# A change to a kernel

A Trainium2 kernel in raw Bass. Each change is traced through the code before it is run; then its result is given, and at the end why.

## The inputs

From the reference program:

~~~python
kernel_name = 'mk_gnn_resnorm_d1_gnn_r8_35aaa1'
_drawn_inputs = setup_inputs
def setup_inputs(seed: int=0):
    np.random.seed(seed)
    _w = jnp.asarray
    def _rec_inputs():
        import jax
        import jax.numpy as jnp
        _gk = jax.random.key(seed)
        x = -0.0005121 + 1.001 * jax.random.normal(jax.random.fold_in(_gk, 1), (6250, 64), jnp.float32)
        src = jax.random.randint(jax.random.fold_in(_gk, 2), (200000,), 0, 6250, jnp.int32)
        dst = jax.random.randint(jax.random.fold_in(_gk, 3), (200000,), 0, 6250, jnp.int32)
        _o = jnp.argsort(dst, stable=True)
        src = src[_o]
        dst = dst[_o]
        edge_attr_64 = -9.77346e-05 + 0.999888 * jax.random.normal(jax.random.fold_in(_gk, 12), (200000, 64), jnp.float32)
        return (x, src, dst, edge_attr_64)
    x, src, dst, edge_attr_64 = _rec_inputs()
    def _L0_gnn_setup():
        import jax, jax.numpy as jnp
        import numpy as np
        N_NODES = 6250
        N_EDGES = 100000
        D_EDGE = 64
        D_NODE = 64
        D_IN = 2 * D_EDGE + D_NODE
        D_HID = 256
        D_OUT = 64
        key = jax.random.key(seed)
        ks = jax.random.split(key, 6)
        node_feat = jax.random.normal(ks[0], (N_NODES, D_NODE), dtype=jnp.float32)
        edge_feat = jax.random.normal(ks[1], (N_EDGES, D_EDGE), dtype=jnp.float32)
        senders = jax.random.randint(ks[2], (N_EDGES,), 0, N_NODES, dtype=jnp.int32)
        receivers = jax.random.randint(ks[3], (N_EDGES,), 0, N_NODES, dtype=jnp.int32)
        W1 = jax.random.normal(ks[4], (D_IN, D_HID), dtype=jnp.float32) * (1.0 / np.sqrt(D_IN))
        b1 = jnp.zeros((D_HID,), dtype=jnp.float32)
        W2 = jax.random.normal(ks[5], (D_HID, D_OUT), dtype=jnp.float32) * (1.0 / np.sqrt(D_HID))
        b2 = jnp.zeros((D_OUT,), dtype=jnp.float32)
        return {'node_feat': node_feat, 'edge_feat': edge_feat, 'senders': senders, 'receivers': receivers, 'W1': W1, 'b1': b1, 'W2': W2, 'b2': b2}
    _L0_gnn_all = _L0_gnn_setup()
    _L0_gnn_in = {k: v for k, v in _L0_gnn_all.items() if k in ('W1', 'b1', 'W2', 'b2')}
    del _L0_gnn_all
    return {'x': x, 'src': src, 'dst': dst, 'edge_attr_64': edge_attr_64, 'L0_gnn_W1': _L0_gnn_in['W1'], 'L0_gnn_b1': _L0_gnn_in['b1'], 'L0_gnn_W2': _L0_gnn_in['W2'], 'L0_gnn_b2': _L0_gnn_in['b2']}
def setup_inputs(seed=0):
    import zlib
    import numpy as np
    out = dict(_drawn_inputs(seed))
    spreads = {'L0_gnn_b1': (0.0, 0.355), 'L0_gnn_b2': (0.0, 0.281)}
    factors = {}
    for name, (base, spread) in spreads.items():
        noise = np.random.default_rng([zlib.crc32(name.encode()), seed]).standard_normal(out[name].shape)
        drawn = base * np.exp(spread * noise) if base else spread * noise
        out[name] = jnp.asarray(drawn.astype(out[name].dtype))
    for name, factor in factors.items():
        out[name] = (out[name] * factor).astype(out[name].dtype)
    return out
~~~

## The kernel

This version passes the check below. Parts that the changes do not touch are left out, as marked.

~~~python
from contextlib import ExitStack
import concourse.bass as bass
from concourse import mybir
from concourse.alu_op_type import AluOpType as ALU
N_NODES = 6250
N_EDGES = 200000
D = 64
D_HID = 256
P = 128
EPS = 1e-05
COLS = 16
QUAD = 4
QUADS = COLS // QUAD
CHUNK = P * COLS
N_CHUNKS = -(-N_EDGES // CHUNK)
LAST_EDGES = N_EDGES - (N_CHUNKS - 1) * CHUNK
LAST_PARTS = LAST_EDGES // COLS
PAD = CHUNK - LAST_EDGES
PAIRS = N_CHUNKS // 2
assert N_CHUNKS % 2 == 0 and LAST_EDGES % COLS == 0 and PAD <= LAST_EDGES
OUT_TABLES = 4
TABLE_ROWS = 6400
SPARE = N_NODES
ZERO_TIMES = 5
assert TABLE_ROWS >= N_NODES + P and TABLE_ROWS % P == 0
NT = N_NODES // P
N_TILES = NT + 1
REST = N_NODES - NT * P
GT = 4
assert NT % (2 * GT) == 0
SHARE = 5
SHARE_FROM = COLS - SHARE
GROUP_BLOCKS = 7
GROUP_NODES = GROUP_BLOCKS * P
NODE_GROUPS = -(-N_NODES // GROUP_NODES)
UNITS = 6
SHARE_CHUNKS = N_CHUNKS - 2 - NODE_GROUPS * UNITS
SHARE_PAIRS = SHARE_CHUNKS // 2
UNIT_TILES = SHARE_CHUNKS // UNITS
SLOT_W = 3 * D + 2
OH_BUFS = 3
assert SHARE_CHUNKS % 2 == 0 and SHARE_CHUNKS % UNITS == 0 and UNIT_TILES % OH_BUFS == 0
assert NODE_GROUPS * GROUP_NODES <= TABLE_ROWS
ALL_TABLES = OUT_TABLES + 1
POW = 60
def build(nc, x, src, dst, edges, w1, b1, w2, b2, consts, out):
# ... lines 47 to 49 left out
    ACT = mybir.ActivationFunctionType
    AX = mybir.AxisListType
    fp16 = mybir.dt.float16
    out_tab = nc.dram_tensor("out_tables", (ALL_TABLES * TABLE_ROWS, D), fp32, kind="Internal").ap()
    slot_tab = nc.dram_tensor("slot_tiles", (NODE_GROUPS, P, SHARE_CHUNKS * SLOT_W), bf16, kind="Internal").ap()
    in_tab = nc.dram_tensor("in_table", (TABLE_ROWS, D), fp32, kind="Internal").ap()
    with ExitStack() as ctx:
        def sb(name, shape, dt=fp32):
            return ctx.enter_context(nc.sbuf_tensor(name, shape, dt))
        def ps(name, shape):
            return ctx.enter_context(nc.psum_tensor(name, shape, fp32))
        def sem(name):
            return ctx.enter_context(nc.semaphore(name))
# ... lines 63 to 110 left out
        with ExitStack() as early:
            def sb_early(name, shape, dt=fp32):
                return early.enter_context(nc.sbuf_tensor(name, shape, dt))
# ... lines 114 to 121 left out
            node_hi_i = sb_early("node_hi_i", [P, SHARE_CHUNKS, SHARE], i32)
        with ExitStack() as middle:
            def sb_middle(name, shape, dt=fp32):
                return middle.enter_context(nc.sbuf_tensor(name, shape, dt))
            to_slot = [sb_middle(f"to_slot{b}", [P, SHARE, GROUP_NODES], bf16) for b in range(2)]
            slots_out = [sb_middle(f"slots_out{b}", [P, NODE_GROUPS, SLOT_W], bf16) for b in range(2)]
            slots_in = [sb_middle(f"slots_in{b}", [P, UNIT_TILES, SLOT_W], bf16) for b in range(2)]
            to_node = [sb_middle(f"to_node{k}", [P, GROUP_NODES], bf16) for k in range(OH_BUFS)]
            slot_rel = [sb_middle(f"slot_rel{b}", [P, UNIT_TILES]) for b in range(2)]
            group_sum = sb_middle("group_sum", [P, GROUP_BLOCKS, D])
        with ExitStack() as late:
            def sb_late(name, shape, dt=fp32):
                return late.enter_context(nc.sbuf_tensor(name, shape, dt))
            tabs = [sb_late(f"tabs{b}", [P, ALL_TABLES, GT * D]) for b in range(2)]
            xT = [sb_late(f"xT{b}", [D, GT * P]) for b in range(2)]
            y = sb_late("y", [P, GT, D])
            y_sum = sb_late("y_sum", [P, GT, D])
            hid = sb_late("hid", [P, 2, GT * P])
        room = sb("room", [P, 12200])
        w1io = sb("w1io", [P, D_HID])
        w1x = sb("w1x", [D, D_HID])
        w2s = sb("w2s", [P, 2, 2 * D])
        b1s = sb("b1s", [P, 2])
        b2s = sb("b2s", [P, D])
        xs = sb("xs", [P, N_TILES, D])
        bank = [ps(f"bank{n}", [P, 512]) for n in range(8)]
        ps_nodes = bank[0]
        ps_pay = bank[1]
        ps_win = bank[2]
        ps_winT = bank[3][0:D, 0:P]
        ps_share = bank[4:8]
        s_cst = sem("s_cst")
        s_row = [sem(f"s_row{n}") for n in range(2)]
        s_w = sem("s_w")
        s_x = sem("s_x")
        s_xz = sem("s_xz")
        s_one = sem("s_one")
        s_zero = sem("s_zero")
        s_pad = sem("s_pad")
        s_pre = sem("s_pre")
        s_tp = sem("s_tp")
        s_te = sem("s_te")
        s_b = sem("s_b")
        s_f = [sem(f"s_f{n}") for n in range(2)]
        s_lo_rows = sem("s_lo_rows")
        s_hi_rows = sem("s_hi_rows")
        s_feat = [sem(f"s_feat{b}") for b in range(2)]
        s_hi = sem("s_hi")
        s_rest = sem("s_rest")
        s_mid = sem("s_mid")
        s_lo = sem("s_lo")
        s_nodes = sem("s_nodes")
        s_same = sem("s_same")
        s_hot = sem("s_hot")
        s_rel = sem("s_rel")
        s_pay = sem("s_pay")
        s_quad = sem("s_quad")
        s_ev = sem("s_ev")
        s_wsum = sem("s_wsum")
        s_wT = sem("s_wT")
        s_wadd = sem("s_wadd")
        s_rep = sem("s_rep")
        s_tgt = sem("s_tgt")
        s_free = sem("s_free")
        s_tab = [sem(f"s_tab{k}") for k in range(OUT_TABLES)]
        s_in = sem("s_in")
        s_inl = sem("s_inl")
        s_in_ready = sem("s_in_ready")
        s_inT = sem("s_inT")
        s_ranks = sem("s_ranks")
        s_nodes_in = sem("s_nodes_in")
        s_to_slot = sem("s_to_slot")
        s_slot = sem("s_slot")
        s_slot_ev = sem("s_slot_ev")
        s_slot_out = [sem(f"s_slot_out{b}") for b in range(2)]
        s_slot_in = [sem(f"s_slot_in{b}") for b in range(2)]
        s_slot_rel = sem("s_slot_rel")
        s_to_node = sem("s_to_node")
        s_tile = sem("s_tile")
        s_sums = sem("s_sums")
        s_flush = sem("s_flush")
        s_share_out = sem("s_share_out")
        s_tail = sem("s_tail")
        s_ina = sem("s_ina")
        s_agg = sem("s_agg")
        GROUPS = NT // GT
        x_out = [sb(f"x_out{b}", [P, GT, 2 * D]) for b in range(2)]
        stats = sb("stats", [P, GT, 6])
        mv = sb("mv", [P, GT, 2])
        var_eps = sb("var_eps", [P, GT])
        minus_half = sb("minus_half", [P, GT])
        in_now = sb("in_now", [P, D])
        rstd = sb("rstd", [P, GT])
        s_load = [sem(f"s_load{b}") for b in range(2)]
        s_sum = sem("s_sum")
        s_xg = sem("s_xg")
        s_nt = sem("s_nt")
        s_cat = sem("s_cat")
        s_h = sem("s_h")
        s_relu = sem("s_relu")
        s_o = sem("s_o")
        s_y = sem("s_y")
        s_yb = sem("s_yb")
        s_st = sem("s_st")
        s_ag = sem("s_ag")
        s_mv = sem("s_mv")
        s_rs = sem("s_rs")
        s_ln = sem("s_ln")
        s_out = sem("s_out")
        PRE_FLAG = 24
        W_LOADS = 5
        block = ctx.enter_context(nc.Block())
        class Mode:
            def __init__(self, n, cols=COLS, window=False, share=False, sums=False, only=0):
                self.n, self.cols, self.window, self.share, self.sums, self.only = n, cols, window, share, sums, only
                self.quads = [(QUAD * q, min(QUAD, cols - QUAD * q)) for q in range(-(-cols // QUAD))]
        SHARING = Mode(0, SHARE_FROM, window=True, share=True)
        SUMMING = Mode(0, window=True, sums=True)
        PLAIN = Mode(0, window=True)
        BY_DST = Mode(1)
        SHARE_BY_SRC = Mode(0, only=SHARE_FROM)
        SHARE_QUADS = len(SHARING.quads)
        assert SHARE_QUADS % 2 == 1
        def quad_no(c, mode):
            return SHARE_QUADS * c if mode is SHARING else QUADS * c - (QUADS - SHARE_QUADS) * SHARE_CHUNKS
        def quad_buf(q, b, mode):
            return (b + q) % 2 if mode is SHARING else q % 2
        def main_loop(e, pair, before_group=None, after_group=None):
            with e.Fori(0, SHARE_PAIRS) as i:
                pair(i, SHARING, None)
            with e.Fori(0, NODE_GROUPS) as g:
                if before_group:
                    before_group(g)
                with e.Fori(0, UNITS // 2) as k:
                    pair(g * (UNITS // 2) + k + SHARE_PAIRS, SUMMING, (g, k))
                if after_group:
                    after_group(g)
            pair(PAIRS - 1, PLAIN, None)
        row_view = [v[0:(N_CHUNKS - 1) * CHUNK].rearrange("(c k) -> c k", k=CHUNK) for v in (src, dst)]
        ROUNDS = -(-NODE_GROUPS // 2)
        PRE_RANKS = 19
        def unit_tiles(q):
            return range(UNIT_TILES * q // QUADS, UNIT_TILES * (q + 1) // QUADS)
        TB = 5
        TBATCH = [(n, a, min(a + TB, COLS)) for n in range(2) for a in range(0, COLS, TB)]
        BATCHES = len(TBATCH) // 2
        def tiles_of(t, g, lead=0):
            if isinstance(g, int) and g == GROUPS:
                return t[lead + NT * P:lead + (NT + 1) * P, :]
            return t[bass.ds(g * (GT * P) + lead, GT * P), :].rearrange("(p t) d -> p (t d)", t=GT)
        def tiles_in(g):
            return 1 if isinstance(g, int) and g == GROUPS else GT
        def tile_cols(t, g, n):
            return t[:, bass.ds(g * GT, n), :]
        def all_groups(e, group):
            with e.Fori(0, GROUPS // 2 - 1) as j:
                for b in range(2):
                    group(j, 2 * j + b, b)
            for g in range(GROUPS - 2, GROUPS + 1):
                group(g // 2, g, g % 2)
        @block.sync
        def _(e):
# ... lines 284 to 291 left out
            def load_chunks(pair, first_chunk, last_pair):
                for b in range(2):
                    c = first_chunk + b
                    e.wait_ge(s_rest, c + 1)
                    if last_pair and b == 1:
                        e.wait_ge(s_pad, 1 if first_chunk == N_CHUNKS - 2 else 2)
                        e.dma_start(feat[b][0:LAST_PARTS, :, :],
                                    edges[(N_CHUNKS - 1) * CHUNK:N_EDGES, :].rearrange(
                                        "(p j) d -> p j d", j=COLS)).then_inc(s_feat[b], 16)
                    else:
                        at = (2 * pair + b) * CHUNK
                        e.dma_start(feat[b][:, :, :],
                                    edges[bass.ds(at, CHUNK), :].rearrange(
                                        "(p j) d -> p j d", j=COLS)).then_inc(s_feat[b], 16)
            def load_pair(i, mode, at):
                if mode is not SUMMING:
                    load_chunks(i, 2 * i, mode is PLAIN)
                    return
                g, k = at
# ... lines 311 to 313 left out
                for b in range(2):
                    u = UNITS * g + 2 * k + b
                    e.wait_ge(s_tile, UNIT_TILES * (u + 1) + 1)
                    e.dma_start(slots_in[b][:, :, :].rearrange("p t w -> p (t w)"),
# ... lines 318 to 321 left out
            with e.Fori(0, NODE_GROUPS) as g:
                with e.Fori(0, UNITS // 2) as k:
                    load_pair(g * (UNITS // 2) + k + SHARE_PAIRS, SUMMING, (g, k))
            load_pair(PAIRS - 1, PLAIN, None)
            e.wait_ge(s_pre, PRE_FLAG)
            again = e.value_load(flag_i[0:1, 0:1], min_val=0, max_val=1)
            with e.If(again > 0):
                with e.Fori(PAIRS, 2 * PAIRS - 1) as i:
                    load_chunks(i - PAIRS, 2 * i, False)
                load_chunks(PAIRS - 1, 2 * (2 * PAIRS - 1), True)
                with e.Fori(2 * PAIRS, 2 * PAIRS + SHARE_PAIRS) as i:
                    load_chunks(i - 2 * PAIRS, 2 * i, False)
# ... lines 334 to 336 left out
            def load_group(g, b):
                n = tiles_in(g)
                for k in range(ALL_TABLES):
                    e.dma_start(tabs[b][:, k, 0:n * D], tiles_of(out_tab, g, k * TABLE_ROWS)).then_inc(s_load[b], 16)
            def group(j, g, b):
                if not isinstance(g, int) or g + 2 <= GROUPS:
                    e.wait_ge(s_sum, g + 1)
                    load_group(g + 2, b)
                e.wait_ge(s_ln, g + 1)
                if isinstance(g, int) and g == GROUPS:
                    e.dma_start(out[NT * P:N_NODES, :], xs[0:REST, NT, :]).then_inc(s_out, 16)
                else:
                    e.dma_start(tiles_of(out, g), tile_cols(xs, g, GT).rearrange("p r d -> p (r d)")).then_inc(s_out, 16)
            e.wait_ge(s_agg, 1)
# ... lines 351 to 357 left out
        def _(e):
# ... lines 359 to 362 left out
            def clear(table, s):
                e.dma_start(table.rearrange("(p t r) d -> p t (r d)", p=P, t=ZERO_TIMES),
                            zeros[:, :, :].to_broadcast([P, ZERO_TIMES, zeros.shape[2]])).then_inc(s, 16)
# ... lines 366 to 368 left out
            def uses(k, cols):
                return len(range(k, cols, OUT_TABLES))
            def add_chunk(c, b, mode):
                e.wait_ge(s_tgt, c + 1)
                for t in range(mode.cols):
                    if t % QUAD == 0:
                        e.wait_ge(s_ev, quad_no(c, mode) + t // QUAD + 3)
                    at = bass.IndirectOffsetOnAxis(ap=target[b][:, t:t + 1], axis=0)
                    if mode.window:
                        k, turn = t % OUT_TABLES, t // OUT_TABLES + 1
                        if mode is SHARING:
                            before_it = uses(k, SHARE_FROM) * c + turn
                        else:
                            before_it = uses(k, COLS) * c + (
                                turn - (uses(k, COLS) - uses(k, SHARE_FROM)) * SHARE_CHUNKS)
                        e.wait_ge(s_tab[k], 16 * before_it)
                        e.nop(nofuse=True)
                        e.indirect_dma_start(out_tab, at, payload[b][:, t, :], None,
                                             element_offset=k * TABLE_ROWS * D, compute_op=ALU.add).then_inc(s_tab[k], 16)
                    else:
                        e.wait_ge(s_in, 16 * (COLS * (c - N_CHUNKS) + t + 1))
                        e.nop(nofuse=True)
                        e.indirect_dma_start(in_tab if mode is BY_DST else out_tab, at, payload[b][:, t, :], None,
                                             compute_op=ALU.add).then_inc(s_in, 16)
                    if t == QUAD - 1:
                        e.sem_inc(s_free, 1)
            def add_pair(i, mode, at):
                for b in range(2):
                    add_chunk(2 * i + b, b, mode)
# ... lines 398 to 411 left out
            def group(j, g, b):
                e.wait_ge(s_ag, g + 1)
                e.nop(nofuse=True)
                e.tensor_tensor(rstd[:, 0:tiles_in(g)], var_eps[:, 0:tiles_in(g)], minus_half[:, 0:tiles_in(g)],
                                ALU.pow).then_inc(s_rs, 1)
            all_groups(e, group)
        @block.scalar
        def _(e):
# ... lines 420 to 443 left out
            def split_hi(i, c, b):
                e.wait_ge(s_feat[b], 16 * (i + 1))
                e.wait_ge(s_quad, QUADS * c + 1)
                e.activation(parts[b][:, :, 1:1 + D], feat[b][:, :, :], ACT.Copy).then_inc(s_hi, 1)
            def split_mid(c, b):
                e.wait_ge(s_rest, c + 3)
                e.activation(parts[b][:, :, 1 + D:1 + 2 * D], rest[b][:, :, :], ACT.Copy).then_inc(s_mid, 1)
            def chunk(i, c, b, mode, ahead):
                if ahead:
                    split_hi(i + b, c + 1, 1 - b)
                if mode.share:
                    e.activation(parts[b][:, SHARE_FROM:COLS, 1 + 3 * D:1 + SLOT_W],
                                 share_nodes[:, bass.ds(c, 1), :, :].rearrange("p a k w -> p (a k) w"),
                                 ACT.Copy).then_inc(s_nodes_in, 1)
                e.wait_ge(s_free, c + 1)
                for q, (t, n) in enumerate(mode.quads):
                    e.wait_ge(s_pay, quad_no(c, mode) + q + 1)
                    quad = ps_pay[:, 0:n * (D + 1)].rearrange("p (t d) -> p t d", d=D + 1)
                    e.activation(payload[b][:, t:t + n, :], quad[:, :, 1:D + 1], ACT.Copy)
                    e.activation(weights[b][:, t:t + n], quad[:, :, 0], ACT.Copy).then_inc(s_ev, 1)
                    if ahead and q == 0:
                        split_mid(c + 1, 1 - b)
                if mode.share:
                    e.wait_ge(s_slot_out[b], 16 * (i + 1))
                    for r in range(ROUNDS):
                        e.wait_ge(s_slot, ROUNDS * c + r + 1)
                        n = min(2, NODE_GROUPS - 2 * r)
                        e.activation(slots_out[b][:, 2 * r:2 * r + n, :],
                                     ps_share[r % 2][:, 0:n * SLOT_W].rearrange("p (g w) -> p g w", w=SLOT_W),
                                     ACT.Copy).then_inc(s_slot_ev, 1)
                    e.wait_ge(s_slot_ev, ROUNDS * c + ROUNDS + 2)
                    e.dma_start(slot_tab[:, :, bass.ds(c * SLOT_W, SLOT_W)].rearrange("g p w -> p g w"),
                                slots_out[b][:, :, :]).then_inc(s_slot_out[b], 16)
            def chunk_pair(i, mode, at):
                for b in range(2):
                    chunk(i, 2 * i + b, b, mode, mode is not PLAIN or b == 0)
            def store_group(g):
                e.wait_ge(s_flush, g + 2)
                e.dma_start(out_tab[bass.ds(g * GROUP_NODES + OUT_TABLES * TABLE_ROWS, GROUP_NODES), :].rearrange(
                    "(a p) d -> p a d", p=P), group_sum[:, :, :]).then_inc(s_share_out, 16)
            def prologue(pair):
                split_hi(pair, 2 * pair, 0)
                split_mid(2 * pair, 0)
# ... lines 487 to 490 left out
            with e.If(again > 0):
# ... lines 492 to 496 left out
                for b in range(2):
                    chunk(2 * PAIRS - 1, 4 * PAIRS - 2 + b, b, BY_DST, b == 0)
                prologue(2 * PAIRS)
                with e.Fori(2 * PAIRS, 2 * PAIRS + SHARE_PAIRS - 1) as i:
                    chunk_pair(i, SHARE_BY_SRC, None)
                for b in range(2):
                    chunk(2 * PAIRS + SHARE_PAIRS - 1, 2 * (2 * PAIRS + SHARE_PAIRS - 1) + b, b, SHARE_BY_SRC, b == 0)
            e.sem_inc(s_tail, 1)
            def out_of_transposes(g, b):
                n = tiles_in(g) * P
                e.wait_ge(s_nt, g + 1)
                e.activation(aggT[D:2 * D, bass.ds(g * (GT * P), n)], bank[b][D:2 * D, 0:n], ACT.Copy)
                e.activation(xT[b][:, 0:n], bank[b][0:D, 0:n], ACT.Copy).then_inc(s_cat, 1)
            def group(j, g, b):
                n = tiles_in(g) * P
                e.wait_ge(s_o, g + 1)
                for m in range(2):
                    e.wait_ge(s_h, 2 * g + m + 1)
                    e.activation(hid[:, m, 0:n], bank[4 + m][:, 0:n], ACT.Relu,
                                 bias=b1s[:, m:m + 1]).then_inc(s_relu, 1)
                if not isinstance(g, int) or g < GROUPS:
                    out_of_transposes(g + 1, 1 - b)
            e.wait_ge(s_w, 16 * W_LOADS)
# ... lines 520 to 522 left out
        def _(e):
            steps = [0]
            def step(ins):
                steps[0] += 1
                ins.then_inc(s_pre, 1)
                e.wait_ge(s_pre, steps[0])
# ... lines 529 to 534 left out
            step(e.memset(win_at[:, :], 0))
            for s, first in ((s_wsum, 2), (s_wadd, 1), (s_rest, 2), (s_y, 2), (s_o, 1), (s_quad, QUADS + 1),
                             (s_tile, 2 * UNIT_TILES + 1), (s_slot_ev, 2), (s_flush, 1), (s_share_out, 16),
                             (s_slot_out[0], 16), (s_slot_out[1], 16)):
# ... lines 539 to 564 left out
            e.wait_ge(s_one, 6)
            share = cols_f[0][:, 0:SHARE_CHUNKS, SHARE_FROM:COLS]
            whole = [P, SHARE_CHUNKS * SHARE]
            step(e.tensor_copy(node_i[:, :, :], share))
            step(e.tensor_scalar(node_hi_i[:, :, :], node_i[:, :, :], 0x1F80, None, ALU.bitwise_and))
            e.tensor_copy(share_nodes[:, :, :, 0], node_hi_i[:, :, :])
# ... lines 571 to 606 left out
            def split_rest(c, b):
                e.wait_ge(s_hi, c + 1)
                e.tensor_tensor(rest[b][:, :, :], feat[b][:, :, :], parts[b][:, :, 1:1 + D],
                                ALU.subtract).then_inc(s_rest, 1)
            def split_lo(c, b):
                e.wait_ge(s_mid, c + 1)
                e.tensor_tensor(parts[b][:, :, 1 + 2 * D:1 + 3 * D], rest[b][:, :, :],
                                parts[b][:, :, 1 + D:1 + 2 * D], ALU.subtract).then_inc(s_lo, 1)
            def add_window(c, b, d):
                at = e.value_load(win_at[0:1, bass.ds(d, 1)], min_val=0, max_val=N_NODES)
                e.wait_ge(s_wT, c + 1)
                e.wait_ge(s_wadd, c + 2)
                e.tensor_tensor(aggT[0:D, bass.ds(at, P)], aggT[0:D, bass.ds(at, P)], ps_winT,
                                ALU.add).then_inc(s_wadd, 1)
            def tiles_to_nodes(u, b, tiles):
                for i in tiles:
                    e.wait_ge(s_tile, UNIT_TILES * u + i + 2 - OH_BUFS + 2 * UNIT_TILES)
                    e.nop(nofuse=True)
                    e.tensor_scalar(to_node[i % OH_BUFS][:, :], iota_h[:, :], slot_rel[b][:, i:i + 1], None,
                                    ALU.is_equal).then_inc(s_to_node, 1)
            def chunk(c, b, d, mode, ahead, group, u):
                if mode.window:
                    e.wait_ge(s_quad, QUADS * c + 1)
                    e.tensor_scalar(rel[b][:, :], cols_f[1][:, bass.ds(d, 1), :].rearrange("p a j -> p (a j)"),
                                    off_base[:, bass.ds(d, 1)], None, ALU.subtract).then_inc(s_rel, 1)
                for q in range(QUADS):
                    e.wait_ge(s_quad, QUADS * c + q + 4)
                    if q < len(mode.quads):
                        t, n = mode.quads[q]
                        e.wait_ge(s_nodes, quad_no(c, mode) + q + 1)
                        own = cols_f[mode.n][:, bass.ds(d, 1), t:t + n].rearrange(
                            "p a (j k) -> p (a j) k", k=1).to_broadcast([P, n, P])
                        e.tensor_tensor(same[quad_buf(q, b, mode)][:, 0:n, :],
                                        ps_nodes[:, 0:n * P].rearrange("p (j k) -> p j k", k=P),
                                        own, ALU.is_equal).then_inc(s_same, 1)
                    if mode.window:
                        if q == 0:
                            e.wait_ge(s_rel, c + 1)
                        for j in range(QUAD):
                            hot = e.tensor_scalar(onehot[q % 2][:, j, :], iota_bf[:, :],
                                                  rel[b][:, QUAD * q + j:QUAD * q + j + 1], None, ALU.is_equal)
                        hot.then_inc(s_hot, 1)
                    if mode.share and q < 3:
                        for k in range(2 * q, min(2 * q + 2, SHARE)):
                            last = e.tensor_scalar(to_slot[b][:, k, :], iota_h[:, :],
                                                   slot[:, bass.ds(c, 1), k:k + 1].rearrange("p a k -> p (a k)"),
                                                   None, ALU.is_equal)
                        if q == 2:
                            last.then_inc(s_to_slot, 1)
                    if mode.sums:
                        if q == 0:
                            e.wait_ge(s_slot_in[b], group[1])
                            e.nop(nofuse=True)
                            e.scalar_tensor_tensor(slot_rel[b][:, :], slots_in[b][:, :, 3 * D],
                                                   group_first[:, bass.ds(group[0], 1)], slots_in[b][:, :, 3 * D + 1],
                                                   ALU.subtract, ALU.add).then_inc(s_slot_rel, 1)
                            e.wait_ge(s_slot_rel, u + 1)
                        tiles_to_nodes(u, b, unit_tiles(q))
                    if ahead and q == 0:
                        split_rest(c + 1, 1 - b)
                    if mode.window and q == 1:
                        add_window(c, b, d)
                    if ahead and q == 2:
                        split_lo(c + 1, 1 - b)
                e.wait_ge(s_ev, quad_no(c, mode) + len(mode.quads) + 2)
                e.wait_ge(s_free, c + 1)
                n = mode.cols
                e.tensor_scalar(repeated[:, 0:n], weights[b][:, 0:n], unweight, 2.5, ALU.mult, ALU.is_ge).then_inc(s_rep, 1)
                e.wait_ge(s_rep, c + 1)
                first = mode.only
                ins = e.scalar_tensor_tensor(target[b][:, first:n], repeated[:, first:n], spare_row[:, 0:1],
                                             cols_f[mode.n][:, bass.ds(d, 1), first:n].rearrange("p a j -> p (a j)"),
                                             ALU.mult, ALU.max)
                if first:
                    ins = e.tensor_copy(target[b][:, 0:first], spare_row[:, 0:1].to_broadcast([P, first]))
                ins.then_inc(s_tgt, 1)
                if mode.window:
                    e.wait_ge(s_quad, QUADS * c + 9)
                    e.tensor_reduce(win_sum[b][:, :], ps_win[:, 0:3 * D].rearrange("p (k d) -> p d k", k=3),
                                    AX.X, ALU.add).then_inc(s_wsum, 1)
            def pad(c):
                e.wait_ge(s_rest, c + 1)
                e.memset(feat[1][64:P, :, :], 0.0).then_inc(s_pad, 1)
            def chunk_pair(i, mode, at, less=0):
                if mode is PLAIN:
                    pad(2 * i + 1)
                for b in range(2):
                    g, k = at or (0, 0)
                    chunk(2 * i + b, b, 2 * i + b - less, mode, mode is not PLAIN or b == 0,
                          at and (g, (UNITS // 2 * g + k + 1) * 16), UNITS * g + 2 * k + b)
            def flush(g):
                e.wait_ge(s_sums, g + 1)
                e.wait_ge(s_share_out, 16 * (g + 1))
                for k in range(4):
                    n = min(2, GROUP_BLOCKS - 2 * k)
                    last = e.tensor_reduce(group_sum[:, 2 * k:2 * k + n, :],
                                           ps_share[k][:, 0:n * 3 * D].rearrange("p (a k d) -> p a d k", k=3, d=D),
                                           AX.X, ALU.add)
                last.then_inc(s_flush, 1)
            def prologue(c):
                split_rest(c, 0)
                split_lo(c, 0)
            prologue(0)
            main_loop(e, chunk_pair, after_group=flush)
            add_window(N_CHUNKS, 0, N_CHUNKS)
            again = e.value_load(flag_i[0:1, 0:1], min_val=0, max_val=1)
            with e.If(again > 0):
                e.wait_ge(s_hi_rows, 1)
                e.tensor_scalar(part_i[:, :], rows_i[1][:, :], 0x1F80, None, ALU.bitwise_and).then_inc(s_lo_rows, 1)
                e.wait_ge(s_lo_rows, 2)
                e.tensor_tensor(rows_lo[1][:, :], rows_i[1][:, :], part_i[:, :], ALU.subtract).then_inc(s_lo_rows, 1)
                prologue(2 * PAIRS)
                with e.Fori(PAIRS, 2 * PAIRS - 1) as i:
                    chunk_pair(i, BY_DST, None, N_CHUNKS)
                pad(4 * PAIRS - 1)
                for b in range(2):
                    chunk(4 * PAIRS - 2 + b, b, N_CHUNKS - 2 + b, BY_DST, b == 0, None, 0)
                prologue(4 * PAIRS)
                with e.Fori(2 * PAIRS, 2 * PAIRS + SHARE_PAIRS - 1) as i:
                    chunk_pair(i, SHARE_BY_SRC, None, 2 * N_CHUNKS)
                for b in range(2):
                    c = 2 * (2 * PAIRS + SHARE_PAIRS - 1) + b
                    chunk(c, b, c - 2 * N_CHUNKS, SHARE_BY_SRC, b == 0, None, 0)
                e.wait_ge(s_wadd, N_CHUNKS + 3)
                with e.Fori(0, N_TILES) as i:
                    e.wait_ge(s_inT, i + 1)
                    cols = aggT[0:D, bass.ds(i * P, P)]
                    e.tensor_tensor(cols, cols, bank[0][0:D, 0:P], ALU.add).then_inc(s_ina, 1)
                e.wait_ge(s_ina, N_TILES + 1)
            e.wait_ge(s_wadd, N_CHUNKS + 3)
            e.sem_inc(s_in_ready, 1)
            e.sem_inc(s_tail, 1)
            def sum_tables(j, g, b):
                n = tiles_in(g)
                e.tensor_copy(x_out[b][:, 0:n, 0:D], tile_cols(xs, g, n)).then_inc(s_xg, 1)
                e.wait_ge(s_load[b], 16 * ALL_TABLES * (j + 1))
                e.tensor_reduce(x_out[b][:, 0:n, D:2 * D],
                                tabs[b][:, :, 0:n * D].rearrange("p k (r d) -> p r d k", d=D),
                                AX.X, ALU.add).then_inc(s_sum, 1)
            def group(j, g, b):
# ... lines 747 to 759 left out
                e.wait_ge(s_st, g + 1)
                e.nop(nofuse=True)
                for t in range(n):
                    last = e.bn_aggr(mv[:, t, :], stats[:, t, :])
                last.then_inc(s_mv, 1)
                e.wait_ge(s_mv, g + 1)
                e.tensor_scalar(var_eps[:, 0:n], mv[:, 0:n, 1], EPS, None, ALU.add).then_inc(s_ag, 1)
                if not isinstance(g, int) or g + 2 <= GROUPS:
                    sum_tables(j + 1, g + 2, b)
                e.wait_ge(s_rs, g + 1)
# ... lines 770 to 779 left out
        def _(e):
            for w, (n, a, z) in enumerate(TBATCH):
                if w == 0:
                    e.wait_ge(s_cst, 16)
                if a == 0:
                    e.wait_ge(s_f[n], 1)
                if w >= 4:
                    e.wait_ge(s_te, w - 3)
                for j in range(a, z):
                    last = e.transpose(bank[w % 4][:, (j - a) * N_CHUNKS:(j - a + 1) * N_CHUNKS],
                                       rows_f[n][:, j::COLS], ident[0:N_CHUNKS, 0:N_CHUNKS])
                last.then_inc(s_tp, 1)
            e.wait_ge(s_one, 6)
            e.wait_ge(s_pre, 7)
            e.matmul(bank[4][:, 0:N_CHUNKS], ones[0:N_CHUNKS, :], diag[:, :], start=True, stop=True)
            e.matmul(bank[5][:, 0:1], ones[0:N_CHUNKS, :], wide[:, :], start=True, stop=True).then_inc(s_b, 1)
            e.wait_ge(s_pre, PRE_RANKS)
            counts = before[:, :, SHARE, :]
            e.matmul(bank[6][:, 0:SHARE_CHUNKS * NODE_GROUPS], above_bf[:, :], counts, start=True, stop=True)
            e.matmul(bank[7][:, 0:SHARE_CHUNKS * NODE_GROUPS], ones_bf[:, :], counts, start=True, stop=True).then_inc(s_ranks, 1)
            e.wait_ge(s_te, 2 * BATCHES)
            e.wait_ge(s_pre, PRE_FLAG)
            def window_to_columns(c, b):
                e.wait_ge(s_wsum, c + 2)
                e.wait_ge(s_wadd, c + 2)
                e.nop(nofuse=True)
                e.transpose(ps_winT, win_sum[1 - b][:, :], ident).then_inc(s_wT, 1)
            def spread(d, q, n):
                row = ident_bf[0:N_CHUNKS, bass.ds(d, 1)].to_broadcast([N_CHUNKS, P])
                for k, part in enumerate((rows_hi[n], rows_lo[n])):
                    v = part[:, :].rearrange("c (p q j) -> c q j p", q=QUADS, j=QUAD)
                    last = e.matmul(ps_nodes[:, :], row, v[:, q, :, :], start=(k == 0), stop=(k == 1))
                last.then_inc(s_nodes, 1)
            def slot_round(c, b, r):
                e.wait_ge(s_slot_ev, ROUNDS * c + r + 1)
                if r == 0:
                    e.wait_ge(s_to_slot, c + 1)
                    e.wait_ge(s_nodes_in, c + 1)
                for g in range(2 * r, min(2 * r + 2, NODE_GROUPS)):
                    o = g % 2 * SLOT_W
                    for k in range(SHARE):
                        last = e.matmul(ps_share[r % 2][:, o:o + SLOT_W], to_slot[b][:, k, g * P:(g + 1) * P],
                                        parts[b][:, SHARE_FROM + k, 1:], start=(k == 0), stop=(k == SHARE - 1))
                last.then_inc(s_slot, 1)
            def sum_tile(u, b, i):
                e.wait_ge(s_to_node, UNIT_TILES * u + i + 1)
                for a in range(GROUP_BLOCKS):
                    last = e.matmul(ps_share[a // 2][:, a % 2 * 3 * D:(a % 2 + 1) * 3 * D],
                                    to_node[i % OH_BUFS][:, a * P:(a + 1) * P], slots_in[b][:, i, 0:3 * D],
                                    start=False, stop=False)
                last.then_inc(s_tile, 1)
            def zero_sums(g):
                e.wait_ge(s_flush, g + 1)
                e.wait_ge(s_slot_ev, ROUNDS * SHARE_CHUNKS + 2)
                for k in range(4):
                    e.matmul(ps_share[k][:, 0:6 * D], nothing[:, 0:P], nothing[:, :], start=True, stop=False)
            def end_sums(g):
                for k in range(4):
                    last = e.matmul(ps_share[k][:, 0:6 * D], nothing[:, 0:P], nothing[:, :], start=False, stop=True)
                last.then_inc(s_sums, 1)
            def chunk(c, b, d, mode, u):
                spread(d, 0, mode.n)
                e.wait_ge(s_lo, c + 1)
                for q in range(QUADS):
                    if q < len(mode.quads):
                        t0, n = mode.quads[q]
                        e.wait_ge(s_same, quad_no(c, mode) + q + 1)
                        if q + 1 < len(mode.quads):
                            spread(d, q + 1, mode.n)
                        e.wait_ge(s_ev, quad_no(c, mode) + q + 2)
                        for j in range(n):
                            t = t0 + j
                            o = j * (D + 1)
                            w = same[quad_buf(q, b, mode)][:, j, :]
                            e.matmul(ps_pay[:, o:o + D + 1], w, parts[b][:, t, 0:1 + D], start=True, stop=False)
                            for k in (1, 2):
                                last = e.matmul(ps_pay[:, o + 1:o + D + 1], w,
                                                parts[b][:, t, 1 + k * D:1 + (k + 1) * D], start=False, stop=(k == 2))
                        last.then_inc(s_pay, 1)
                    if mode.window and q == 0:
                        window_to_columns(c, b)
                    if mode.share and q == QUADS - 1:
                        for r in range(ROUNDS):
                            slot_round(c, b, r)
                    if mode.sums:
                        for i in unit_tiles(q):
                            sum_tile(u, b, i)
                    if mode.window:
                        e.wait_ge(s_hot, QUADS * c + q + 1)
                        for j in range(QUAD):
                            t = QUAD * q + j
                            last = e.matmul(ps_win[:, 0:3 * D], onehot[q % 2][:, j, :], parts[b][:, t, 1:1 + 3 * D],
                                            start=(t == 0), stop=(t == COLS - 1))
                        last.then_inc(s_quad, 1)
                    else:
                        e.drain().then_inc(s_quad, 1)
            def chunk_pair(i, mode, at, less=0):
                g, k = at or (0, 0)
                for b in range(2):
                    chunk(2 * i + b, b, 2 * i + b - less, mode, UNITS * g + 2 * k + b)
            e.wait_ge(s_hi_rows, 1)
            e.wait_ge(s_lo_rows, 1)
            main_loop(e, chunk_pair, before_group=zero_sums, after_group=end_sums)
            window_to_columns(N_CHUNKS, 0)
            again = e.value_load(flag_i[0:1, 0:1], min_val=0, max_val=1)
            with e.If(again > 0):
                e.wait_ge(s_hi_rows, 2)
                e.wait_ge(s_lo_rows, 3)
                with e.Fori(PAIRS, 2 * PAIRS) as i:
                    chunk_pair(i, BY_DST, None, N_CHUNKS)
                with e.Fori(2 * PAIRS, 2 * PAIRS + SHARE_PAIRS) as i:
                    chunk_pair(i, SHARE_BY_SRC, None, 2 * N_CHUNKS)
                with e.Fori(0, N_TILES) as i:
                    e.wait_ge(s_inl, 16 * i + 16)
                    e.wait_ge(s_ina, i + 1)
                    e.nop(nofuse=True)
                    e.transpose(bank[0][0:D, 0:P], in_now[:, :], ident).then_inc(s_inT, 1)
            e.sem_inc(s_tail, 1)
            def transposes(g, b):
                e.wait_ge(s_sum, g + 1)
                e.wait_ge(s_xg, g + 1)
                n = tiles_in(g)
                for t in range(n):
                    last = e.transpose(bank[b][:, t:n * P:n], x_out[b][:, t, :], ident)
                last.then_inc(s_nt, 1)
            def group(j, g, b):
                n = tiles_in(g)
                e.wait_ge(s_cat, g + 1)
                for m in range(2):
                    h = bank[4 + m][:, 0:n * P]
                    e.matmul(h, w1io[:, m * P:(m + 1) * P], aggT[:, bass.ds(g * (GT * P), n * P)],
                             start=True, stop=False)
                    e.matmul(h, w1x[:, m * P:(m + 1) * P], xT[b][:, 0:n * P], start=False, stop=True).then_inc(s_h, 1)
                if not isinstance(g, int) or g < GROUPS:
                    transposes(g + 1, 1 - b)
                e.wait_ge(s_relu, 2 * g + 2)
                e.wait_ge(s_y, g + 1)
                for t in range(n):
                    for m in range(2):
                        last = e.matmul(bank[6 + b][:, t * P:(t + 1) * P], hid[:, m, t:n * P:n], w2s[:, m, :],
                                        start=(m == 0), stop=(m == 1))
                last.then_inc(s_o, 1)
            e.wait_ge(s_x, 32)
            e.wait_ge(s_w, 16 * W_LOADS)
            e.wait_ge(s_in_ready, 1)
            transposes(0, 0)
            all_groups(e, group)
def kernel(x, src, dst, edge_attr_64, L0_gnn_W1, L0_gnn_b1, L0_gnn_W2, L0_gnn_b2):
    import numpy as np
    from concourse import bacc
    from concourse.bass_utils import run_bass_kernel_spmd
    part = np.arange(P, dtype=np.float32)[:, None]
    consts = np.concatenate([np.eye(P, dtype=np.float32), np.tile(part.T, (P, 1)),
                             np.exp2(POW - part), np.exp2(part - POW), part, (part < part.T),
                             np.tile(np.arange(GROUP_NODES), (P, 1)),
                             np.tile(np.arange(NODE_GROUPS + 1) * GROUP_NODES, (P, 1)),
                             np.tile(np.arange(NODE_GROUPS) * P, (P, 1))], axis=1).astype(np.float32)
    inputs = {"x": x, "src": src, "dst": dst, "edge_attr": edge_attr_64, "w1": L0_gnn_W1, "b1": L0_gnn_b1,
              "w2": L0_gnn_W2, "b2": L0_gnn_b2, "consts": consts}
    arrays = {f"in_{k}": np.ascontiguousarray(v) for k, v in inputs.items()}
    nc = bacc.Bacc("TRN2", target_bir_lowering=False, num_devices=1)
    args = [nc.dram_tensor(k, v.shape, mybir.dt.from_np(v.dtype), kind="ExternalInput").ap()
            for k, v in arrays.items()]
    out = nc.dram_tensor("out", (N_NODES, D), mybir.dt.float32, kind="ExternalOutput").ap()
# ... lines 944 to 947 left out
~~~

## The check

Each version is built for the chip and then run in the instruction-level simulator with its race detector on. The run must end, and the outputs must be finite and agree with the reference within bounds. A version can fail by a data race, a semaphore race, a deadlock, NaN or inf, wrong values, a read of memory that it has not written, or a refusal by the build. The simulator fills memory that was never written with NaN and refuses most reads of bytes that still belong to an earlier tile.

## Change 1, to the kernel above

~~~diff
--- before.py
+++ after.py
@@ -176,6 +176,7 @@
         s_rel = sem("s_rel")
         s_pay = sem("s_pay")
         s_quad = sem("s_quad")
+        s_win = sem("s_win")
         s_ev = sem("s_ev")
         s_wsum = sem("s_wsum")
         s_wT = sem("s_wT")
@@ -681,7 +682,10 @@
                     ins = e.tensor_copy(target[b][:, 0:first], spare_row[:, 0:1].to_broadcast([P, first]))
                 ins.then_inc(s_tgt, 1)
                 if mode.window:
-                    e.wait_ge(s_quad, QUADS * c + 9)
+                    if mode.share:
+                        e.wait_ge(s_win, c + 1)
+                    else:
+                        e.wait_ge(s_quad, QUADS * c + 9)
                     e.tensor_reduce(win_sum[b][:, :], ps_win[:, 0:3 * D].rearrange("p (k d) -> p d k", k=3),
                                     AX.X, ALU.add).then_inc(s_wsum, 1)
             def pad(c):
@@ -837,8 +841,9 @@
                 for k in range(4):
                     last = e.matmul(ps_share[k][:, 0:6 * D], nothing[:, 0:P], nothing[:, :], start=False, stop=True)
                 last.then_inc(s_sums, 1)
-            def chunk(c, b, d, mode, u):
-                spread(d, 0, mode.n)
+            def chunk(c, b, d, mode, u, more):
+                if not mode.window:
+                    spread(d, 0, mode.n)
                 e.wait_ge(s_lo, c + 1)
                 for q in range(QUADS):
                     if q < len(mode.quads):
@@ -858,27 +863,32 @@
                         last.then_inc(s_pay, 1)
                     if mode.window and q == 0:
                         window_to_columns(c, b)
-                    if mode.share and q == QUADS - 1:
-                        for r in range(ROUNDS):
-                            slot_round(c, b, r)
-                    if mode.sums:
-                        for i in unit_tiles(q):
-                            sum_tile(u, b, i)
                     if mode.window:
                         e.wait_ge(s_hot, QUADS * c + q + 1)
                         for j in range(QUAD):
                             t = QUAD * q + j
                             last = e.matmul(ps_win[:, 0:3 * D], onehot[q % 2][:, j, :], parts[b][:, t, 1:1 + 3 * D],
                                             start=(t == 0), stop=(t == COLS - 1))
-                        last.then_inc(s_quad, 1)
+                        last.then_inc(s_win if mode.share and q == QUADS - 1 else s_quad, 1)
+                        if q == QUADS - 1:
+                            if more:
+                                spread(d + 1, 0, mode.n)
+                            if mode.share:
+                                for r in range(ROUNDS):
+                                    slot_round(c, b, r)
+                                e.drain().then_inc(s_quad, 1)
+                        if mode.sums:
+                            for i in unit_tiles(q):
+                                sum_tile(u, b, i)
                     else:
                         e.drain().then_inc(s_quad, 1)
             def chunk_pair(i, mode, at, less=0):
                 g, k = at or (0, 0)
                 for b in range(2):
-                    chunk(2 * i + b, b, 2 * i + b - less, mode, UNITS * g + 2 * k + b)
+                    chunk(2 * i + b, b, 2 * i + b - less, mode, UNITS * g + 2 * k + b, mode is not PLAIN or b == 0)
             e.wait_ge(s_hi_rows, 1)
             e.wait_ge(s_lo_rows, 1)
+            spread(0, 0, 0)
             main_loop(e, chunk_pair, before_group=zero_sums, after_group=end_sums)
             window_to_columns(N_CHUNKS, 0)
             again = e.value_load(flag_i[0:1, 0:1], min_val=0, max_val=1)
~~~

### Trace

1. The hunks in order.
 - A new semaphore `s_win`.
 - Vector `chunk`: in sharing mode the reduction of `ps_win` (bank 2) waits for `s_win >= c + 1`. The other window modes keep `s_quad >= QUADS * c + 9`.
 - PE `chunk` gets the argument `more`; the opening `spread(d, 0, mode.n)` (bank 0, `s_nodes`) remains only outside the window modes.
 - PE body: `slot_round` (banks 4 and 5, `s_slot`) moves behind the last window matmuls, and so does `sum_tile` (banks 4 to 7, `s_tile`) in each quad. The last sharing quad increments `s_win`, and a drain behind the slot rounds increments `s_quad`. `spread(d + 1, 0, mode.n)` is issued in the last quad.
 - `chunk_pair` passes `more`, and `spread(0, 0, 0)` stands ahead of `main_loop`.

2. Constants. `N_CHUNKS` = 98, `NODE_GROUPS` = 7, `SHARE_CHUNKS` = 98 - 2 - 42 = 54, `SHARE_PAIRS` = 27, `UNIT_TILES` = 9, `ROUNDS` = 4. Sharing has 11 columns in quads of 4, 4 and 3, so `SHARE_QUADS` = 3. `s_quad` is seeded with 5.

3. `s_quad` counts. Does each chunk still give four? Sharing: q = 0, 1, 2 through `last.then_inc`, q = 3 through `e.drain().then_inc(s_quad, 1)`. Summing and PLAIN: four from matmuls, since the conditional picks `s_win` only with `mode.share`. After quad q of chunk c the value is 4c + q + 6, as before. At c = 0 it ends at 9, at c = 53 at 221. All increments come from the PE queue. Matmuls complete in program order and the drain waits for an idle engine (the Trainium skill's PSUM page calls a drain the sound place for a standalone increment), so the values climb in order.

4. `s_win`: one increment per sharing chunk from zero; vector chunk c needs c + 1. It hangs on the last q = 3 matmul into `ps_win`, and matmuls complete in order, so all sixteen columns are summed. Can PE overwrite bank 2 before the reduction? Chunk c + 1 writes it only behind `window_to_columns(c + 1, ...)`, which waits for `s_wsum >= c + 3`. The seed 2 plus c + 1 reductions gives exactly that. The new work issued meanwhile writes banks 0, 4 and 5, not bank 2, so there is no bank conflict with the reduction.

5. Vector formerly left a sharing chunk knowing `s_quad >= 4c + 9`. What in chunk c + 1 relied on it?
 - q = 0 waits for 4c + 8, so chunk c quad 2 is done. `onehot[0]` was last read in quad 2: covered.
 - `same[quad_buf]`: chunk c with b = 0 uses buffers 0, 1, 0; chunk c + 1 uses 1, 0, 1. Its q = 0 rewrites buffer 1, last read by payload quad 1: covered. Its q = 1 rewrites buffer 0, read by quad 2, under a wait for 4c + 9.
 - Transition: chunk 53 (b = 1) uses 1, 0, 1; chunk 54 starts at buffer 0, last read in quad 1. Covered again.
 - `onehot[1]`, read by window q = 3, is rewritten at q = 1 under 4c + 9.
 - `to_slot[1 - b]` at q = 0 was read by the slot rounds of chunk c - 1, whose drain gave 4c + 5, below 4c + 8.
 - `split_rest` rewrites `rest` only after `s_hi`, and scalar's `split_hi` for that chunk sits behind its earlier `split_mid`.

6. `parts[b]`: scalar `split_hi` for chunk c waits for `s_quad >= 4c + 1`, the end of chunk c - 2. Slot rounds now follow the window matmuls; do they escape the guard? No: in sharing mode that count comes from the drain behind them. The `ACT.Copy` of `share_nodes` into `parts[b]` in chunk c follows `split_hi(c + 1)`, which waits for 4c + 5, so the rounds of chunk c - 2 are finished. `sum_tile` does not read `parts`.

7. The early spread. Who still reads `ps_nodes`? In sharing, quad 2 waited for `s_same >= 3c + 3` before PE reached q = 3; in summing, q = 3 waited for its own `s_same`. So every comparison from bank 0 is done. Next, vector needs `s_nodes >= quad_no + 1`. Initial spread 1, then two more inside chunk 0, then the early one: value 4 for chunk 1, `quad_no` 3, needed 4. It matches. At chunk 53 the early spread is for d = 54, n = 0, valid for summing. At chunk 95 it is for d = 96, at 96 for 97 (`more` true at b = 0), and chunk 97 issues none. The total equals the old one. `BY_DST` starts with its own spread. The largest index 97 is inside `ident_bf[0:N_CHUNKS, ...]`, and `mode.n` is 0 in every window mode.

8. First spread: it stands after the `s_te`, `s_pre`, `s_hi_rows` and `s_lo_rows` waits, where the old first spread also began. Its operands are `ident_bf`, `rows_hi[0]` and `rows_lo[0]`, names already used by the same function; the batch reads of bank 0 are covered by `s_te >= 2 * BATCHES`.

9. Summing: `sum_tile` follows the `s_quad` increment. Are its buffers protected by `s_quad`? `to_node` for tile T waits for `s_tile >= T + 17`; with seed 19 that is completion of tile T - 3, exact for three buffers. `slots_in[b]` reload waits for 9u + 10, the end of unit u - 2. Both use `s_tile`. `slot_rel[b]` is read only by vector, and its rewrite two chunks later follows `s_quad >= 4c + 4`, behind all PE waits on `s_to_node` of chunk c - 2. `flush` waits for `s_sums`, behind every tile.

10. Can this order lock up? Summing q: vector gives `same`, hot vectors, then tiles. Tiles per quad are 2, 2, 2, 3, so T - 3 always lies in an earlier quad, which PE sums without needing vector in q. PE's hot wait for q is met before vector's tile waits. At the end vector needs 4c + 9, which PE now gives ahead of the tiles 6 to 8 that vector already made.
 Sharing: the rounds wait for `s_to_slot` (vector q = 2), `s_nodes_in` (scalar's start of chunk c, needing 4c + 5) and `s_slot_ev`. Scalar evicts after the payload quads, with `split_mid(c + 1)` needing vector's q = 0 of chunk c. Vector at chunk c + 1, q = 1 waits for the drain, but nothing in the rounds of c needs that vector step. No cycle shows.

11. PSUM flags. Spread starts and stops in its own bank 0; the window group in bank 2 is closed before the rounds. The sums run in banks 4 to 7 with `start=False` after `zero_sums`, and no start matmul enters those banks within a group. Change of order does not disturb them.

12. Left-out lines in `load_pair`, the scalar and gpsimd preambles are not visible; the printed waits suffice for the moved work.

13. Weighing: the riskiest access is the early write of `ps_nodes`, closed by `e.wait_ge(s_same, quad_no(c, mode) + q + 1)` of the last quad; the other is the late slot-round read of `parts`, closed by the drain's `s_quad` increment. No fault remains among the places followed, so the forecast is that the version passes.

Verdict before the run: it passes the check (chance of passing: 91 in 100).

### Result

The version passed the check.

## Why change 1 passed

A near version failed with a data race:

~~~text
RaceCondition: Single-core race (core 0)
WRITE(parts0) without proper synchronization with prior op READ(parts0) which is PE instruction #5066, but this WRITE is only synchronized with PE instructions through #5065.
Prior Instruction I-4587 :  PE Matmult wait:S[s_hot]>=R[PE_tmp_4584] out=[dt.float32@bank2_set:[[512, 128], [1, 192]]] in=[dt.bfloat16@parts0_set+2341:[[3120, 128], [1, 192]], dt.bfloat16@onehot1_set:[[512, 128], [1, 128]]] start_tensor_calc=False stop_tensor_calc=False tile_size=(128, 128) tile_position=(0, 0) 
[cut]
~~~

From that version to this one:

~~~diff
--- before.py
+++ after.py
@@ -683,5 +683,8 @@
                 ins.then_inc(s_tgt, 1)
                 if mode.window:
-                    e.wait_ge(s_win, c + 1)
+                    if mode.share:
+                        e.wait_ge(s_win, c + 1)
+                    else:
+                        e.wait_ge(s_quad, QUADS * c + 9)
                     e.tensor_reduce(win_sum[b][:, :], ps_win[:, 0:3 * D].rearrange("p (k d) -> p d k", k=3),
                                     AX.X, ALU.add).then_inc(s_wsum, 1)
@@ -867,5 +870,5 @@
                             last = e.matmul(ps_win[:, 0:3 * D], onehot[q % 2][:, j, :], parts[b][:, t, 1:1 + 3 * D],
                                             start=(t == 0), stop=(t == COLS - 1))
-                        last.then_inc(s_win if q == QUADS - 1 else s_quad, 1)
+                        last.then_inc(s_win if mode.share and q == QUADS - 1 else s_quad, 1)
                         if q == QUADS - 1:
                             if more:
@@ -874,5 +877,5 @@
                                 for r in range(ROUNDS):
                                     slot_round(c, b, r)
-                            e.nop(nofuse=True).then_inc(s_quad, 1)
+                                e.drain().then_inc(s_quad, 1)
                         if mode.sums:
                             for i in unit_tiles(q):
~~~

The weakest place is the last quad. Scalar may rewrite `parts[b]` in `split_hi` once `e.wait_ge(s_quad, QUADS * c + 1)` passes, which counts the fourth increment of chunk c - 2. That count must mean that the matmuls reading `parts[b]` have completed.

In the near version the last window matmul of each window chunk incremented `s_win`, and `s_quad` came from `e.nop(nofuse=True).then_inc(s_quad, 1)`. The message names a read of parts0 at offset 2341 = 12 * 195 + 1, so t = 12, the first matmul of quad 3, with `onehot1`. The write was ordered only through PE instruction #5065, one short of #5066. The writer is cut off; `split_hi` is likely.

The rule comes from the Trainium skill's PSUM page: a nop is a sequencer instruction whose increment can fire with a matmul in flight, while a matmul's own increment or a drain's marks completion.

Here sharing chunks use `e.drain().then_inc(s_quad, 1)` behind the slot rounds, and summing and PLAIN chunks put `s_quad` back on the window matmul. Every fourth count again covers the reads of `parts`. Vector waits for `s_win` only where `mode.share` holds. The early spread is safe because each comparison from bank 0 has been awaited through `s_same`. The chip was not run.

The trace in hindsight. The forecast was right. Steps 3 and 6 decided it: the fourth `s_quad` increment comes from a drain or a matmul, and 4c + 1 is the end of chunk c - 2 (5 + 4(c - 1)). The 4c + 9 waits, 3c + 3, 9u + 10, T + 17 and the 2, 2, 2, 3 tile split all agree with the code. The pass settles, for the simulator, the doubts about deadlock in step 10 and about bank 0 in step 7. Step 8 leaned on left-out lines for who writes `ident_bf` and the row tables and who empties bank 0; step 12 names left-out parts.

To carry over. When a semaphore increment moves off the last reading matmul to make room for later work, check that its new carrier is a completing engine instruction or a drain, not a nop with neither a wait on that matmul nor a drain before it, and recount what each waiter infers from it.
